# A change to a kernel

A Trainium2 kernel in raw Bass. Each change is traced through the code before it is run; then its result is given, and at the end why.

## The inputs

From the reference program:

~~~python
kernel_name = 'mk_adj_resnorm_d2_adj_512_d1fbb5'
_drawn_inputs = setup_inputs
def setup_inputs(seed: int = 0):
    np.random.seed(seed)
    _w = jnp.asarray
    def _rec_inputs():
        import jax
        import jax.numpy as jnp
        _gk = jax.random.key(seed)
        x = -0.0005207 + 1.001 * jax.random.normal(jax.random.fold_in(_gk, 1), (16, 1024, 512), jnp.float32)
        _a = jax.random.bernoulli(jax.random.fold_in(_gk, 2), 0.015625, (16, 1024, 1024))
        adj = _a.astype(jnp.int32)
        return x, adj
    x, adj = _rec_inputs()
    def _L0_gnn_setup():
        import jax, jax.numpy as jnp
        import numpy as np
        NEG_INF = -1e+30
        NEG_SLOPE = 0.2
        key = jax.random.key(seed)
        k1, k2, k3, k4, k5 = jax.random.split(key, 5)
        B, N, D, H = (2, 2048, 512, 8)
        k = D // H
        return {'x': jax.random.normal(k1, (B, N, D), dtype=jnp.float32), 'A': jax.random.randint(k2, (B, N, N), 0, 2, dtype=jnp.int32), 'W_proj': jax.random.normal(k3, (D, D), dtype=jnp.float32) * (1.0 / np.sqrt(D)), 'W_att': jax.random.normal(k4, (H, 2 * k), dtype=jnp.float32) * (1.0 / np.sqrt(2 * k)), 'b_att': jax.random.normal(k5, (H,), dtype=jnp.float32) * 0.01}
    _L0_gnn_all = _L0_gnn_setup()
    _L0_gnn_in = {k: v for k, v in _L0_gnn_all.items() if k in ('W_proj', 'W_att', 'b_att', )}
    del _L0_gnn_all
    def _L1_gnn_setup():
        import jax, jax.numpy as jnp
        import numpy as np
        NEG_INF = -9000000000000000.0
        ALPHA = 0.2
        key = jax.random.key(seed)
        k1, k2, k3, k4, k5 = jax.random.split(key, 5)
        B, N, F_in, F_out, H = (4, 2048, 512, 64, 8)
        x = jax.random.normal(k1, (B, N, F_in), dtype=jnp.float32)
        adj = jax.random.randint(k2, (B, N, N), 0, 2, dtype=jnp.int32)
        W = jax.random.normal(k3, (H, F_in, F_out), dtype=jnp.float32) * (1.0 / np.sqrt(F_in))
        a1 = jax.random.normal(k4, (H, F_out), dtype=jnp.float32) * (1.0 / np.sqrt(2 * F_out))
        a2 = jax.random.normal(k5, (H, F_out), dtype=jnp.float32) * (1.0 / np.sqrt(2 * F_out))
        return {'x': x, 'adj': adj, 'W': W, 'a1': a1, 'a2': a2}
    _L1_gnn_all = _L1_gnn_setup()
    _L1_gnn_in = {k: v for k, v in _L1_gnn_all.items() if k in ('W', 'a1', 'a2', )}
    del _L1_gnn_all
    return {
        "x": x,
        "adj": adj,
        "L0_gnn_W_proj": _L0_gnn_in["W_proj"],
        "L0_gnn_W_att": _L0_gnn_in["W_att"],
        "L0_gnn_b_att": _L0_gnn_in["b_att"],
        "L1_gnn_W": _L1_gnn_in["W"],
        "L1_gnn_a1": _L1_gnn_in["a1"],
        "L1_gnn_a2": _L1_gnn_in["a2"],
    }
def setup_inputs(seed=0):
    import zlib
    import numpy as np
    out = dict(_drawn_inputs(seed))
    spreads = {}
    factors = {'L0_gnn_b_att': 64.0}
    for name, (base, spread) in spreads.items():
        noise = np.random.default_rng([zlib.crc32(name.encode()), seed]).standard_normal(out[name].shape)
        drawn = base * np.exp(spread * noise) if base else spread * noise
        out[name] = jnp.asarray(drawn.astype(out[name].dtype))
    for name, factor in factors.items():
        out[name] = (out[name] * factor).astype(out[name].dtype)
    return out
~~~

## The kernel

This version passes the check below. Parts that the changes do not touch are left out, as marked.

~~~python
import numpy as np
import concourse.bass as bass
from concourse import mybir
from contextlib import ExitStack
fp32 = mybir.dt.float32
bf16 = mybir.dt.bfloat16
fp8 = mybir.dt.float8e4
int32 = mybir.dt.int32
ALU = mybir.AluOpType
ACT = mybir.ActivationFunctionType
AX = mybir.AxisListType
P = 128
B, N, D = 16, 1024, 512
H, K = 8, 64
T = N // P
F = D // P
KD = K + 1
PARTS = 3
W3 = PARTS * KD
UNITS = 2 * B
SLOPE = 0.2
EPS = 1e-5
EDGE = 2.0 ** -6
SIGN_TO_EDGE = 4
CHUNK = 2
NCHUNK = T // CHUNK
HALF = T // 2
assert H * K == D
def gat_two_layers(nc, x, adj, W0, att0, b0, W1, a1, a2, ident_in, select_in, out):
    ctx = ExitStack()
    with ctx:
        def sb(name, shape, dt):
            return ctx.enter_context(nc.sbuf_tensor(name, shape, dt))
        def pb(name, shape, dt):
            return ctx.enter_context(nc.psum_tensor(name, shape, dt))
        def sem(name):
            return ctx.enter_context(nc.semaphore(name))
# ... lines 38 to 41 left out
        weight = [sb(f"weight{l}", [P, F, D], fp32) for l in range(2)]
        score_w = [sb(f"score_w{l}", [P, F, 2 * H], fp32) for l in range(2)]
        score_b = sb("score_b", [P, 2, 2 * H], fp32)
        half_neg = sb("half_neg", [P, HALF], fp32)
        xs = [sb(f"xs{p}", [P, T, D], fp32) for p in range(2)]
        mask = [sb(f"mask{p}", [P, T, N], fp8) for p in range(2)]
        adj_rows = sb("adj_rows", [P, 2, N], bf16)
# ... lines 49 to 66 left out
        y_parts = [sb(f"y_parts{k}", [P, 2, T, PARTS, KD], bf16) for k in range(2)]
        sums = [sb(f"sums{k}", [P, T, 2, KD], fp32) for k in range(2)]
        den = [sb(f"den{k}", [P, 3, T], fp32) for k in range(2)]
        o = sb("o", [P, T, D], fp32)
        stats = sb("stats", [P, T, 6], fp32)
        mv = sb("mv", [P, T, 2], fp32)
        rstd = sb("rstd", [P, T], fp32)
        staged = sb("staged", [P, 2, 2, D], fp32)
        s_ps = [pb(f"s_ps{k}", [P, N], fp32) for k in range(2)]
        acc = [pb(f"acc{k}", [P, 512], fp32) for k in range(2)]
        misc = pb("misc", [P, 512], fp32)
        misc_b = misc[:, :].bitcast(bf16).rearrange("p (t n) -> p t n", t=T)
        wide = pb("wide", [P, 512], fp32)
        const_in = sem("const_in")
        w_in = sem("w_in")
        att_in = sem("att_in")
        x_in = [[sem(f"x_in{p}{k}") for k in range(2)] for p in range(2)]
        adj_in = [sem(f"adj_in{k}") for k in range(2)]
        out_stored = [sem(f"out_stored{k}") for k in range(2)]
        setup_dve = sem("setup_dve")
# ... lines 87 to 93 left out
        mask_ps = sem("mask_ps")
# ... lines 95 to 100 left out
        exps = sem("exps")
        mean_copied = sem("mean_copied")
        rounded = sem("rounded")
        acc_read = sem("acc_read")
        neg_made = sem("neg_made")
        edges = sem("edges")
        rest = sem("rest")
        sd_copied = sem("sd_copied")
        mask_copied = sem("mask_copied")
        guard = sem("guard")
        sT_made = sem("sT_made")
        sT_copied = sem("sT_copied")
        dens = sem("dens")
        residual = sem("residual")
        normed = sem("normed")
        applied = sem("applied")
        scaled = sem("scaled")
        combined = sem("combined")
        summed = sem("summed")
        rstds = sem("rstds")
        GUARD = 6
        def wait(eng, s, value):
            if not isinstance(value, int) or value > 0:
                eng.wait_ge(s, value)
        def stand_apart(eng):
            eng.sem_inc(passed, 1)
        def phases(eng, phase):
            phase(-1, 3)
            phase(0, 0)
            loops = B // 2 - 1
            with eng.Fori(0, loops) as i:
                for phi in (1, 2, 3):
                    phase(i, phi)
                phase(i + 1, 0)
            for phi in (1, 2, 3):
                phase(loops, phi)
            phase(loops + 1, 0)
        def parts_of(pair, phi):
            if not isinstance(pair, int):
                return True, True, True
            u = 4 * pair + phi
            return 0 <= u < UNITS, u + 1 < UNITS, u - 1 >= 0
        def next_phase(pair, phi):
            return (pair, phi + 1) if phi < 3 else (pair + 1, 0)
        def prev_phase(pair, phi):
            return (pair, phi - 1) if phi > 0 else (pair - 1, 3)
        def graph_of(pair, phi):
            return 2 * pair + phi % 2
        def mask_graph(pair, phi):
            return graph_of(*next_phase(pair, phi)) if phi in (0, 3) else None
        mask_jobs = {0: (2, 5), 1: (2, 5), 2: (0,), 3: (0,), 4: (0,), 5: (0,)}
        prep_heads = (2, 3, 4, 5)
        def mask_tile(h, it):
            at = [(a, b) for a in sorted(mask_jobs) for b in mask_jobs[a]]
            return at.index((h, it)) if (h, it) in at else None
        def heads_ahead(pair, phi, h):
            attn, prep, _ = parts_of(pair, phi)
            if h < H - 1:
                return (pair, phi, h + 1) if attn else None
            return (*next_phase(pair, phi), 0) if prep else None
        def head_behind(pair, phi, h):
            attn, _, ends = parts_of(pair, phi)
            if h > 0:
                return (pair, phi, h - 1) if attn else None
            return (*prev_phase(pair, phi), H - 1) if ends else None
        def unit(pair, phi):
            return 4 * pair + phi
        block = ctx.enter_context(nc.Block())
        @block.sync
        def _(sp):
# ... lines 171 to 178 left out
                             v.rearrange("(a h) o -> a h o", a=1).to_broadcast([P, H, K])).then_inc(att_in, 16)
            sp.dma_start(score_b[:, 0, 0:H], b0.rearrange("(a h) -> a h", a=1).to_broadcast([P, H]))\
              .then_inc(att_in, 16)
            def load_x(g, p, half):
                tiles = slice(half * HALF, (half + 1) * HALF)
                src = x[bass.ds(g, 1)].rearrange("a (t p) d -> p (a t) d", p=P)
                sp.dma_start(xs[p][:, tiles, :], src[:, tiles, :]).then_inc(x_in[p][half], 16)
            for half in range(2):
                load_x(0, 0, half)
            def phase(pair, phi):
                attn, prep, ends = parts_of(pair, phi)
                done = T * unit(*prev_phase(pair, phi))
                g = graph_of(*prev_phase(pair, phi))
                final = ends and phi in (0, 3)
                for k in range(T // 2):
                    if final:
                        wait(sp, applied, done + 2 * (k + 1))
                        dst = out[bass.ds(g, 1)].rearrange("a (t p) d -> p (a t) d", p=P)
                        sp.dma_start(dst[:, 2 * k:2 * k + 2, :], staged[:, k % 2, :, :])\
                          .then_inc(out_stored[k % 2], 16)
                    if k % 2 == 1 and prep and attn and phi in (0, 3):
                        load_x(mask_graph(pair, phi), (phi + 1) % 2, k // 2)
            phases(sp, phase)
            for k in range(2):
                sp.wait_ge(out_stored[k], 16 * (2 * B + 1))
        @block.gpsimd
        def _(pool):
            def load_adj(g, it):
                src = adj[bass.ds(g, 1)].rearrange("a (t p) j -> p (a t) j", p=P)
                pool.dma_start(adj_rows[:, it % 2, :], src[:, it, :]).then_inc(adj_in[it % 2], 16)
# ... lines 209 to 214 left out
            def scale_head(pair, phi, h):
                u, q = unit(pair, phi), phi % 2
                g = H * u + h
                if h == 0:
                    pool.wait_ge(exps, u + 1)
                    pool.wait_ge(h_copied, T * (u + 1))
                for k in range(2):
                    wait(pool, rest, 4 * g - 1 + k)
                    factor = uvpq[q][:, 2 + k, :, h:h + 1].to_broadcast([P, T, KD])
                    nc.gpsimd.tensor_tensor(y[:, k], h_ones[q][:, :, h, :], factor, ALU.mult).then_inc(scaled, 1)
            def combine_head(pair, phi, h):
                u, q = unit(pair, phi), phi % 2
                g = H * u + h
                s, r = sums[h % 2], den[h % 2]
                pool.wait_ge(acc_read, T * (g + 1))
                for k in range(2):
                    factor = uvpq[q][:, k, :, h:h + 1].to_broadcast([P, T, KD])
                    nc.gpsimd.tensor_tensor(s[:, :, k, :], s[:, :, k, :], factor, ALU.mult).then_inc(combined, 1)
                pool.wait_ge(combined, 6 * g + 2)
                nc.gpsimd.tensor_tensor(s[:, :, 0, :], s[:, :, 0, :], s[:, :, 1, :], ALU.add).then_inc(combined, 1)
                oh, fill = o[:, :, h * K:(h + 1) * K], s[:, :, 1, 0:K]
                pool.wait_ge(dens, 3 * g + 3)
                if h == 0:
                    wait(pool, residual, T * u)
                    pool.wait_ge(mean_copied, u + 1)
                nc.gpsimd.tensor_tensor(fill, r[:, 0:1, :].rearrange("p a t -> p t a").to_broadcast([P, T, K]),
                                        h_mean[q][:, h:h + 1, :].to_broadcast([P, T, K]), ALU.mult)\
                  .then_inc(combined, 1)
                nc.gpsimd.tensor_tensor(oh, s[:, :, 0, 0:K],
                                        r[:, 2:3, :].rearrange("p a t -> p t a").to_broadcast([P, T, K]), ALU.mult)\
                  .then_inc(combined, 1)
                pool.wait_ge(combined, 6 * g + 5)
                nc.gpsimd.tensor_tensor(oh, oh, fill, ALU.add).then_inc(combined, 1)
            def rstd_half(pair, phi, half):
                u = unit(pair, phi)
                tiles = slice(half * HALF, (half + 1) * HALF)
                pool.wait_ge(normed, 2 * (T * u + HALF * (half + 1)))
                stand_apart(pool)
                nc.gpsimd.tensor_scalar(rstd[:, tiles], mv[:, tiles, 1], EPS, None, ALU.add).then_inc(rstds, 1)
                pool.wait_ge(rstds, 4 * u + 2 * half + 1)
                nc.gpsimd.tensor_tensor(rstd[:, tiles], rstd[:, tiles], half_neg[:, :], ALU.pow).then_inc(rstds, 1)
            def sum_tile(pair, phi, t):
                u, q = unit(pair, phi), phi % 2
                if t == 0:
                    return
                pool.wait_ge(h_copied, T * u + t + 1)
                if t == 1:
                    wait(pool, mean_ps, u)
                else:
                    pool.wait_ge(summed, (T - 1) * u + t - 1)
                first = h_ones[q][:, 0, :, 0:K] if t == 1 else h_sum[:, :].rearrange("p (h o) -> p h o", h=H)
                nc.gpsimd.tensor_tensor(h_sum[:, :].rearrange("p (h o) -> p h o", h=H), first,
                                        h_ones[q][:, t, :, 0:K], ALU.add).then_inc(summed, 1)
            def phase(pair, phi):
                attn, prep, ends = parts_of(pair, phi)
                if phi == 1 and not (isinstance(pair, int) and pair == B // 2 - 1):
                    pool.wait_ge(mask_ps, T * (2 * pair + 2))
                    for it in range(2):
                        load_adj(2 * pair + 2, it)
                for h in range(H):
                    ahead, behind = heads_ahead(pair, phi, h), head_behind(pair, phi, h)
                    if ahead:
                        scale_head(*ahead)
                    if behind:
                        combine_head(*behind)
                    if ends and h in (1, 2):
                        rstd_half(*prev_phase(pair, phi), h - 1)
                    if prep and h in prep_heads:
                        for k in range(2):
                            sum_tile(*next_phase(pair, phi), 2 * (h - prep_heads[0]) + k)
                    if prep and phi in (0, 3):
                        g = mask_graph(pair, phi)
                        for it in mask_jobs.get(h, ()):
                            t = mask_tile(h, it)
                            if t < T - 2 or phi == 3:
                                pool.wait_ge(mask_ps, T * g + t + 1)
                                load_adj(g if t < T - 2 else g + 1, (t + 2) % T)
            phases(pool, phase)
        @block.scalar
        def _(act):
            def sign_tile(pair, phi, h, t):
                u, q = unit(pair, phi), phi % 2
                g = H * u + h
                if t == 0:
                    act.wait_ge(s_rows, g + 1)
                    act.wait_ge(sd_copied, T * (u + 1))
                    wait(act, attended, T * (g - 1))
                    stand_apart(act)
                nc.scalar.activation(neg[h % 2][:, t, :], s_ps[h % 2][:, :], ACT.Sign,
                                     bias=sd[q][:, t, H + h:H + h + 1], saturate=False).then_inc(signed, 1)
            def round_part(pair, phi, h, part, k):
                g = H * unit(pair, phi) + h
                if part == 0:
                    act.wait_ge(scaled, 2 * g + k + 1)
                else:
                    act.wait_ge(rest, 4 * g + k + 1)
                nc.scalar.activation(y_parts[h % 2][:, k, :, part, :], y[:, k], ACT.Copy).then_inc(rounded, 1)
            def copy_xT(pair, phi, t):
                n = T * unit(pair, phi) + t
                act.wait_ge(xT_ps, n + 1)
                wait(act, sd_ps, n - 1)
                nc.scalar.activation(xT[:, t % 2], misc[:, :].rearrange("p (k n) -> p k n", k=F), ACT.Copy)\
                  .then_inc(xT_copied, 1)
            def copy_h(pair, phi, t):
                act.wait_ge(h_ps, T * unit(pair, phi) + t + 1)
                nc.scalar.activation(h_ones[phi % 2][:, t, :, 0:K], wide[:, :].rearrange("p (h o) -> p h o", h=H),
                                     ACT.Copy).then_inc(h_copied, 1)
            def phase(pair, phi):
                _, prep, _ = parts_of(pair, phi)
                nxt = next_phase(pair, phi)
                for h in range(H):
                    ahead = heads_ahead(pair, phi, h)
                    for t in range(T):
                        if h == 6 and t == 6 and prep:
                            act.wait_ge(guard, GUARD * (unit(*nxt) + 1))
                            nc.scalar.activation(uvpq[nxt[1] % 2][:, :, :, :], args[:, :, :, :], ACT.Exp)\
                              .then_inc(exps, 1)
                        if ahead:
                            sign_tile(*ahead, t)
                            if t in (1, 2, 4, 6):
                                round_part(*ahead, *{1: (0, 0), 2: (0, 1), 4: (1, 0), 6: (1, 1)}[t])
                        if prep and h in prep_heads and t in (1, 3, 5, 7):
                            tile = 2 * (h - prep_heads[0]) + t // 4
                            (copy_xT if t in (1, 5) else copy_h)(*nxt, tile)
                    if h == 7 and prep:
                        act.wait_ge(mean_ps, unit(*nxt) + 1)
                        nc.scalar.activation(h_mean[nxt[1] % 2][:, :, :],
                                             wide[:, :].rearrange("p (h o) -> p h o", h=H), ACT.Copy,
                                             scale=1.0 / N).then_inc(mean_copied, 1)
# ... lines 344 to 346 left out
        def _(dve):
# ... lines 348 to 378 left out
            def make_edges(pair, phi, h, c):
                g = H * unit(pair, phi) + h
                tiles = slice(c * CHUNK, (c + 1) * CHUNK)
                n32, p32, m32 = (b[:, tiles, :].bitcast(int32) for b in (neg[h % 2], pos[h % 2], mask[phi % 2]))
                dve.wait_ge(signed, T * g + CHUNK * (c + 1))
                nc.vector.scalar_tensor_tensor(n32, n32, SIGN_TO_EDGE, m32, ALU.logical_shift_right,
                                               ALU.bitwise_and).then_inc(neg_made, 1)
                dve.wait_ge(neg_made, NCHUNK * g + c + 1)
                nc.vector.tensor_tensor(p32, n32, m32, ALU.bitwise_xor).then_inc(edges, 1)
            def split_y(pair, phi, h, part, k):
                g = H * unit(pair, phi) + h
                yp = y_parts[h % 2]
                dve.wait_ge(rounded, 4 * g + 2 * part + k + 1)
                dst = y[:, k] if part == 0 else yp[:, k, :, 2, :]
                nc.vector.tensor_tensor(dst, y[:, k], yp[:, k, :, part, :], ALU.subtract).then_inc(rest, 1)
# ... lines 394 to 402 left out
            def add_residual(pair, phi, t):
                u, p = unit(pair, phi), phi % 2
                if t == 0:
                    dve.wait_ge(combined, 6 * H * (u + 1))
                if phi < 2:
                    nc.vector.scalar_tensor_tensor(xs[p][:, t, :], o[:, t, :], 0.0, xs[p][:, t, :], ALU.max, ALU.add)\
                      .then_inc(residual, 1)
                else:
                    nc.vector.tensor_tensor(xs[p][:, t, :], o[:, t, :], xs[p][:, t, :], ALU.add).then_inc(residual, 1)
            def norm_tile(pair, phi, t):
                n = T * unit(pair, phi) + t
                dve.wait_ge(residual, n + 1)
                nc.vector.bn_stats(stats[:, t, :], xs[phi % 2][:, t, :]).then_inc(normed, 1)
                dve.wait_ge(normed, 2 * n + 1)
                stand_apart(dve)
                nc.vector.bn_aggr(mv[:, t, :], stats[:, t, :]).then_inc(normed, 1)
            def apply_tile(pair, phi, t):
                u, p = unit(pair, phi), phi % 2
                dst = xs[p][:, t, :] if phi < 2 else staged[:, t // 2 % 2, t % 2, :]
                if t % HALF == 0:
                    dve.wait_ge(rstds, 4 * u + 2 * (t // HALF + 1))
                if phi >= 2 and t % 2 == 0:
                    wait(dve, out_stored[t // 2 % 2], 16 * (2 * graph_of(pair, phi) + t // 4 + 1))
                nc.vector.tensor_scalar(dst, xs[p][:, t, :], mv[:, t, 0:1], rstd[:, t:t + 1], ALU.subtract, ALU.mult)\
                  .then_inc(applied, 1)
            def copy_sd(pair, phi, t):
                u = unit(pair, phi)
                dve.wait_ge(sd_ps, T * u + t + 1)
                nc.vector.tensor_tensor(sd[phi % 2][:, t, :], misc[:, 0:2 * H], score_b[:, phi // 2, :], ALU.add)\
                  .then_inc(sd_copied, 1)
            def copy_mask(g, p, it):
                dve.wait_ge(mask_ps, T * g + it + 1)
                stand_apart(dve)
                nc.vector.tensor_scalar(mask[p][:, :, it * P:(it + 1) * P], misc_b, 0.0, EDGE, ALU.is_gt, ALU.mult, saturate=False)\
                  .then_inc(mask_copied, 1)
# ... lines 438 to 471 left out
            def copy_sT(pair, phi):
                dve.wait_ge(sT_ps, unit(pair, phi) + 1)
                nc.vector.tensor_copy(sT[phi % 2][:, :].rearrange("p (t n) -> p t n", t=T), misc_b)\
                  .then_inc(sT_copied, 1)
            def phase(pair, phi):
                attn, prep, ends = parts_of(pair, phi)
                nxt, prv = next_phase(pair, phi), prev_phase(pair, phi)
                for h in range(H):
                    ahead, behind = heads_ahead(pair, phi, h), head_behind(pair, phi, h)
                    for it in range(T):
                        if attn:
                            read_acc(pair, phi, h, it)
                        if prep and phi in (0, 3) and mask_tile(h, it) is not None:
                            copy_mask(mask_graph(pair, phi), (phi + 1) % 2, mask_tile(h, it))
                        if ahead and it in (2, 3, 5, 7):
                            split_y(*ahead, *{2: (0, 0), 3: (0, 1), 5: (1, 0), 7: (1, 1)}[it])
                        if ahead and it % 2 == 1:
                            make_edges(*ahead, it // 2)
                        if behind and it == 6:
                            denominators(*behind)
                        if ends:
                            if h == 1 and it < HALF:
                                for k in range(2):
                                    add_residual(*prv, 2 * it + k)
                            if h == 1 and it >= HALF:
                                norm_tile(*prv, it - HALF)
                            if h == 2 and it < HALF:
                                norm_tile(*prv, it + HALF)
                            if h in (2, 3) and it in (0, 1):
                                for k in range(2):
                                    apply_tile(*prv, HALF * (h - 2) + 2 * it + k)
                        if prep and h in prep_heads and it in (3, 7):
                            copy_sd(*nxt, 2 * (h - prep_heads[0]) + it // 4)
                        if prep and h == 6:
                            if it == 0:
                                guard_a(*nxt)
                            if it == 2:
                                guard_b(*nxt)
                            if it == 4:
                                guard_c(*nxt)
                            if it == 6:
                                copy_sT(*nxt)
            phases(dve, phase)
        @block.tensor
        def _(pe):
# ... lines 517 to 526 left out
            def attend(pair, phi, h, it):
                g = H * unit(pair, phi) + h
                n = T * g + it
                wait(pe, acc_read, n - 1)
                if it == 0:
                    pe.wait_ge(rest, 4 * g + 4)
                stand_apart(pe)
                cols = slice(it * P, (it + 1) * P)
                for k, edge in enumerate((pos[h % 2], neg[h % 2])):
# ... lines 536 to 543 left out
            def transpose_mask(g, it):
                pe.wait_ge(adj_in[it % 2], 16 * (T // 2 * g + it // 2 + 1))
                for t in range(T):
                    last = nc.tensor.transpose(misc_b[:, t, :], adj_rows[:, it % 2, t * P:(t + 1) * P], ident_b[:, :])
                last.then_inc(mask_ps, 1)
            def transpose_x(pair, phi, t):
                u, p = unit(pair, phi), phi % 2
                if phi < 2:
                    if t % HALF == 0:
                        pe.wait_ge(x_in[p][t // HALF], 16 * (pair + 1))
                else:
                    pe.wait_ge(applied, T * (u - 2) + t + 1)
                for k in range(F):
                    last = nc.tensor.transpose(misc[:, k * P:(k + 1) * P], xs[p][:, t, k * P:(k + 1) * P], ident[:, :])
                last.then_inc(xT_ps, 1)
            def project(pair, phi, t):
                u, l = unit(pair, phi), phi // 2
                n = T * u + t
                pe.wait_ge(xT_copied, n + 1)
                if t == 0:
                    wait(pe, mean_copied, u)
                else:
                    pe.wait_ge(h_copied, n)
                for k in range(F):
                    last = nc.tensor.matmul(wide[:, :], xT[:, t % 2, k, :], weight[l][:, k, :],
                                            start=(k == 0), stop=(k == F - 1))
                last.then_inc(h_ps, 1)
                for k in range(F):
                    last = nc.tensor.matmul(misc[:, 0:2 * H], xT[:, t % 2, k, :], score_w[l][:, k, :],
                                            start=(k == 0), stop=(k == F - 1))
                last.then_inc(sd_ps, 1)
            def phase(pair, phi):
                attn, prep, ends = parts_of(pair, phi)
                nxt = next_phase(pair, phi)
                u = unit(*nxt)
                empty = (sT_copied, u)
                for h in range(H):
                    ahead = heads_ahead(pair, phi, h)
                    if ahead and attn:
                        rows_of_s(*ahead)
                    for it in range(T):
                        if attn:
                            attend(pair, phi, h, it)
                        if not prep:
                            continue
                        if phi in (0, 3) and mask_tile(h, it) is not None:
                            wait(pe, *empty)
                            g, mt = mask_graph(pair, phi), mask_tile(h, it)
                            transpose_mask(g, mt)
                            empty = (mask_copied, T * g + mt + 1)
                        if h in prep_heads and it in (1, 3, 4, 6):
                            t = 2 * (h - prep_heads[0]) + it // 4
                            if it in (1, 4):
                                wait(pe, *empty)
                                transpose_x(*nxt, t)
                            else:
                                project(*nxt, t)
                                empty = (sd_copied, T * u + t + 1)
                        if h == 6 and it == 1:
                            wait(pe, *empty)
                            pe.wait_ge(guard, GUARD * u + 1)
                            nc.tensor.transpose(misc[:, 0:P], d_max[:, :], ident[:, :]).then_inc(guard_ps, 1)
                        if h == 6 and it == 3:
# ... lines 607 to 612 left out
                            for t in range(T):
                                last = nc.tensor.transpose(misc_b[:, t, :], s_parts[:, t, :], ident_b[:, :])
                            last.then_inc(sT_ps, 1)
                        if h == 7 and it == 3:
                            pe.wait_ge(summed, (T - 1) * (u + 1))
                            pe.wait_ge(h_copied, T * (u + 1))
                            nc.tensor.matmul(wide[:, :], ones[:, :], h_sum[:, :], start=True, stop=True)\
                              .then_inc(mean_ps, 1)
# ... lines 621 to 624 left out
def kernel(x, adj, L0_gnn_W_proj, L0_gnn_W_att, L0_gnn_b_att, L1_gnn_W, L1_gnn_a1, L1_gnn_a2):
# ... lines 626 to 638 left out
    aps = [nc.dram_tensor(f"in_{n}", a.shape, mybir.dt.from_np(a.dtype), kind="ExternalInput").ap()
           for n, a in ins.items()]
    out = nc.dram_tensor("out_x", (B, N, D), fp32, kind="ExternalOutput").ap()
# ... lines 642 to 645 left out
~~~

## The check

Each version is built for the chip and then run in the instruction-level simulator with its race detector on. The run must end, and the outputs must be finite and agree with the reference within bounds. A version can fail by a data race, a semaphore race, a deadlock, NaN or inf, wrong values, a read of memory that it has not written, or a refusal by the build. The simulator fills memory that was never written with NaN and refuses most reads of bytes that still belong to an earlier tile.

## Change 1, to the kernel above

~~~diff
--- before.py
+++ after.py
@@ -24,7 +24,8 @@
 SIGN_TO_EDGE = 4
 CHUNK = 2
 NCHUNK = T // CHUNK
-HALF = T // 2
+PAIR = 2
+PAIRS = T // PAIR
 assert H * K == D
 def gat_two_layers(nc, x, adj, W0, att0, b0, W1, a1, a2, ident_in, select_in, out):
     ctx = ExitStack()
@@ -42,7 +43,7 @@
         weight = [sb(f"weight{l}", [P, F, D], fp32) for l in range(2)]
         score_w = [sb(f"score_w{l}", [P, F, 2 * H], fp32) for l in range(2)]
         score_b = sb("score_b", [P, 2, 2 * H], fp32)
-        half_neg = sb("half_neg", [P, HALF], fp32)
+        half_neg = sb("half_neg", [P, PAIR], fp32)
         xs = [sb(f"xs{p}", [P, T, D], fp32) for p in range(2)]
         mask = [sb(f"mask{p}", [P, T, N], fp8) for p in range(2)]
         adj_rows = sb("adj_rows", [P, 2, N], bf16)
@@ -71,6 +72,7 @@
         stats = sb("stats", [P, T, 6], fp32)
         mv = sb("mv", [P, T, 2], fp32)
         rstd = sb("rstd", [P, T], fp32)
+        shift = sb("shift", [P, T], fp32)
         staged = sb("staged", [P, 2, 2, D], fp32)
         s_ps = [pb(f"s_ps{k}", [P, N], fp32) for k in range(2)]
         acc = [pb(f"acc{k}", [P, 512], fp32) for k in range(2)]
@@ -80,7 +82,7 @@
         const_in = sem("const_in")
         w_in = sem("w_in")
         att_in = sem("att_in")
-        x_in = [[sem(f"x_in{p}{k}") for k in range(2)] for p in range(2)]
+        x_in = [[sem(f"x_in{p}{k}") for k in range(PAIRS)] for p in range(2)]
         adj_in = [sem(f"adj_in{k}") for k in range(2)]
         out_stored = [sem(f"out_stored{k}") for k in range(2)]
         setup_dve = sem("setup_dve")
@@ -101,6 +103,7 @@
         exps = sem("exps")
         mean_copied = sem("mean_copied")
         rounded = sem("rounded")
+        applied = sem("applied")
         acc_read = sem("acc_read")
         neg_made = sem("neg_made")
         edges = sem("edges")
@@ -113,8 +116,8 @@
         dens = sem("dens")
         residual = sem("residual")
         normed = sem("normed")
-        applied = sem("applied")
         scaled = sem("scaled")
+        rest_v = sem("rest_v")
         combined = sem("combined")
         summed = sem("summed")
         rstds = sem("rstds")
@@ -148,11 +151,11 @@
             return 2 * pair + phi % 2
         def mask_graph(pair, phi):
             return graph_of(*next_phase(pair, phi)) if phi in (0, 3) else None
-        mask_jobs = {0: (2, 5), 1: (2, 5), 2: (0,), 3: (0,), 4: (0,), 5: (0,)}
-        prep_heads = (2, 3, 4, 5)
-        def mask_tile(h, it):
-            at = [(a, b) for a in sorted(mask_jobs) for b in mask_jobs[a]]
-            return at.index((h, it)) if (h, it) in at else None
+        MASK_AT = [(0, 1), (0, 5), (2, 1), (3, 2), (4, 2), (4, 7), (5, 5), (6, 7)]
+        TURN_AT = [(2, 4), (3, 0), (3, 3), (3, 6), (4, 0), (4, 3), (5, 0), (5, 3)]
+        PROJECT_AT = [(2, 6), (3, 2), (3, 5), (3, 7), (4, 2), (4, 5), (5, 2), (5, 5)]
+        def job(places, h, it):
+            return places.index((h, it)) if (h, it) in places else None
         def heads_ahead(pair, phi, h):
             attn, prep, _ = parts_of(pair, phi)
             if h < H - 1:
@@ -179,25 +182,25 @@
                              v.rearrange("(a h) o -> a h o", a=1).to_broadcast([P, H, K])).then_inc(att_in, 16)
             sp.dma_start(score_b[:, 0, 0:H], b0.rearrange("(a h) -> a h", a=1).to_broadcast([P, H]))\
               .then_inc(att_in, 16)
-            def load_x(g, p, half):
-                tiles = slice(half * HALF, (half + 1) * HALF)
+            def load_x(g, p, k):
+                tiles = slice(k * PAIR, (k + 1) * PAIR)
                 src = x[bass.ds(g, 1)].rearrange("a (t p) d -> p (a t) d", p=P)
-                sp.dma_start(xs[p][:, tiles, :], src[:, tiles, :]).then_inc(x_in[p][half], 16)
-            for half in range(2):
-                load_x(0, 0, half)
+                sp.dma_start(xs[p][:, tiles, :], src[:, tiles, :]).then_inc(x_in[p][k], 16)
+            for k in range(PAIRS):
+                load_x(0, 0, k)
             def phase(pair, phi):
                 attn, prep, ends = parts_of(pair, phi)
                 done = T * unit(*prev_phase(pair, phi))
                 g = graph_of(*prev_phase(pair, phi))
                 final = ends and phi in (0, 3)
-                for k in range(T // 2):
+                for k in range(PAIRS):
                     if final:
                         wait(sp, applied, done + 2 * (k + 1))
                         dst = out[bass.ds(g, 1)].rearrange("a (t p) d -> p (a t) d", p=P)
                         sp.dma_start(dst[:, 2 * k:2 * k + 2, :], staged[:, k % 2, :, :])\
                           .then_inc(out_stored[k % 2], 16)
-                    if k % 2 == 1 and prep and attn and phi in (0, 3):
-                        load_x(mask_graph(pair, phi), (phi + 1) % 2, k // 2)
+                    if prep and attn and phi in (0, 3):
+                        load_x(mask_graph(pair, phi), (phi + 1) % 2, k)
             phases(sp, phase)
             for k in range(2):
                 sp.wait_ge(out_stored[k], 16 * (2 * B + 1))
@@ -219,20 +222,29 @@
                     pool.wait_ge(exps, u + 1)
                     pool.wait_ge(h_copied, T * (u + 1))
                 for k in range(2):
-                    wait(pool, rest, 4 * g - 1 + k)
+                    wait(pool, rest, 3 * g - 1 + k)
                     factor = uvpq[q][:, 2 + k, :, h:h + 1].to_broadcast([P, T, KD])
                     nc.gpsimd.tensor_tensor(y[:, k], h_ones[q][:, :, h, :], factor, ALU.mult).then_inc(scaled, 1)
-            def combine_head(pair, phi, h):
+            def rest_of_v(pair, phi, h):
+                g = H * unit(pair, phi) + h
+                pool.wait_ge(rounded, 4 * g + 1)
+                nc.gpsimd.tensor_tensor(y[:, 0], y[:, 0], y_parts[h % 2][:, 0, :, 0, :], ALU.subtract)\
+                  .then_inc(rest_v, 1)
+            def combine_sums(pair, phi, h):
                 u, q = unit(pair, phi), phi % 2
                 g = H * u + h
-                s, r = sums[h % 2], den[h % 2]
+                s = sums[h % 2]
                 pool.wait_ge(acc_read, T * (g + 1))
                 for k in range(2):
                     factor = uvpq[q][:, k, :, h:h + 1].to_broadcast([P, T, KD])
                     nc.gpsimd.tensor_tensor(s[:, :, k, :], s[:, :, k, :], factor, ALU.mult).then_inc(combined, 1)
                 pool.wait_ge(combined, 6 * g + 2)
                 nc.gpsimd.tensor_tensor(s[:, :, 0, :], s[:, :, 0, :], s[:, :, 1, :], ALU.add).then_inc(combined, 1)
-                oh, fill = o[:, :, h * K:(h + 1) * K], s[:, :, 1, 0:K]
+            def divide_sums(pair, phi, h):
+                u, q = unit(pair, phi), phi % 2
+                g = H * u + h
+                s, r = sums[h % 2], den[h % 2]
+                o_h, fill = o[:, :, h * K:(h + 1) * K], s[:, :, 1, 0:K]
                 pool.wait_ge(dens, 3 * g + 3)
                 if h == 0:
                     wait(pool, residual, T * u)
@@ -240,19 +252,22 @@
                 nc.gpsimd.tensor_tensor(fill, r[:, 0:1, :].rearrange("p a t -> p t a").to_broadcast([P, T, K]),
                                         h_mean[q][:, h:h + 1, :].to_broadcast([P, T, K]), ALU.mult)\
                   .then_inc(combined, 1)
-                nc.gpsimd.tensor_tensor(oh, s[:, :, 0, 0:K],
+                nc.gpsimd.tensor_tensor(o_h, s[:, :, 0, 0:K],
                                         r[:, 2:3, :].rearrange("p a t -> p t a").to_broadcast([P, T, K]), ALU.mult)\
                   .then_inc(combined, 1)
                 pool.wait_ge(combined, 6 * g + 5)
-                nc.gpsimd.tensor_tensor(oh, oh, fill, ALU.add).then_inc(combined, 1)
-            def rstd_half(pair, phi, half):
-                u = unit(pair, phi)
-                tiles = slice(half * HALF, (half + 1) * HALF)
-                pool.wait_ge(normed, 2 * (T * u + HALF * (half + 1)))
+                nc.gpsimd.tensor_tensor(o_h, o_h, fill, ALU.add).then_inc(combined, 1)
+            def rstd_pair(pair, phi, k):
+                n = PAIRS * unit(pair, phi) + k
+                tiles = slice(k * PAIR, (k + 1) * PAIR)
+                pool.wait_ge(normed, 2 * PAIR * (n + 1))
                 stand_apart(pool)
                 nc.gpsimd.tensor_scalar(rstd[:, tiles], mv[:, tiles, 1], EPS, None, ALU.add).then_inc(rstds, 1)
-                pool.wait_ge(rstds, 4 * u + 2 * half + 1)
+                nc.gpsimd.tensor_scalar(shift[:, tiles], mv[:, tiles, 0], -1.0, None, ALU.mult).then_inc(rstds, 1)
+                pool.wait_ge(rstds, 4 * n + 1)
                 nc.gpsimd.tensor_tensor(rstd[:, tiles], rstd[:, tiles], half_neg[:, :], ALU.pow).then_inc(rstds, 1)
+                pool.wait_ge(rstds, 4 * n + 3)
+                nc.gpsimd.tensor_tensor(shift[:, tiles], shift[:, tiles], rstd[:, tiles], ALU.mult).then_inc(rstds, 1)
             def sum_tile(pair, phi, t):
                 u, q = unit(pair, phi), phi % 2
                 if t == 0:
@@ -273,22 +288,31 @@
                         load_adj(2 * pair + 2, it)
                 for h in range(H):
                     ahead, behind = heads_ahead(pair, phi, h), head_behind(pair, phi, h)
+                    norm = prev_phase(pair, phi) if ends and h == 2 else None
                     if ahead:
                         scale_head(*ahead)
+                    if norm:
+                        rstd_pair(*norm, 1)
                     if behind:
-                        combine_head(*behind)
-                    if ends and h in (1, 2):
-                        rstd_half(*prev_phase(pair, phi), h - 1)
-                    if prep and h in prep_heads:
-                        for k in range(2):
-                            sum_tile(*next_phase(pair, phi), 2 * (h - prep_heads[0]) + k)
-                    if prep and phi in (0, 3):
-                        g = mask_graph(pair, phi)
-                        for it in mask_jobs.get(h, ()):
-                            t = mask_tile(h, it)
-                            if t < T - 2 or phi == 3:
-                                pool.wait_ge(mask_ps, T * g + t + 1)
-                                load_adj(g if t < T - 2 else g + 1, (t + 2) % T)
+                        combine_sums(*behind)
+                    if ahead:
+                        rest_of_v(*ahead)
+                    if norm:
+                        rstd_pair(*norm, 2)
+                    if behind:
+                        divide_sums(*behind)
+                    if norm:
+                        rstd_pair(*norm, 3)
+                    if ends and h == 1:
+                        rstd_pair(*prev_phase(pair, phi), 0)
+                    for it in range(T):
+                        if prep and job(PROJECT_AT, h, it) is not None:
+                            sum_tile(*next_phase(pair, phi), job(PROJECT_AT, h, it))
+                        t = job(MASK_AT, h, it)
+                        if prep and phi in (0, 3) and t is not None and (t < T - 2 or phi == 3):
+                            g = mask_graph(pair, phi)
+                            pool.wait_ge(mask_ps, T * g + t + 1)
+                            load_adj(g if t < T - 2 else g + 1, (t + 2) % T)
             phases(pool, phase)
         @block.scalar
         def _(act):
@@ -306,8 +330,10 @@
                 g = H * unit(pair, phi) + h
                 if part == 0:
                     act.wait_ge(scaled, 2 * g + k + 1)
+                elif k == 0:
+                    act.wait_ge(rest_v, g + 1)
                 else:
-                    act.wait_ge(rest, 4 * g + k + 1)
+                    act.wait_ge(rest, 3 * g + 1)
                 nc.scalar.activation(y_parts[h % 2][:, k, :, part, :], y[:, k], ACT.Copy).then_inc(rounded, 1)
             def copy_xT(pair, phi, t):
                 n = T * unit(pair, phi) + t
@@ -319,23 +345,41 @@
                 act.wait_ge(h_ps, T * unit(pair, phi) + t + 1)
                 nc.scalar.activation(h_ones[phi % 2][:, t, :, 0:K], wide[:, :].rearrange("p (h o) -> p h o", h=H),
                                      ACT.Copy).then_inc(h_copied, 1)
+            def apply_tile(pair, phi, t):
+                u, p = unit(pair, phi), phi % 2
+                k = t // PAIR
+                dst = xs[p][:, t, :] if phi < 2 else staged[:, k % 2, t % PAIR, :]
+                if t % PAIR == 0:
+                    act.wait_ge(rstds, 4 * (PAIRS * u + k + 1))
+                if phi >= 2 and t % PAIR == 0:
+                    act.wait_ge(out_stored[k % 2], 16 * (2 * graph_of(pair, phi) + k // 2 + 1))
+                nc.scalar.activation(dst, xs[p][:, t, :], ACT.Identity, bias=shift[:, t:t + 1], scale=rstd[:, t:t + 1])\
+                  .then_inc(applied, 1)
+            SIGNS = {0: (0, 1), 1: (2,), 2: (3,), 3: (4,), 4: (5,), 5: (6,), 6: (7,)}
+            ROUND = {1: (0, 0), 2: (0, 1), 4: (1, 0), 5: (1, 1)}
+            APPLY = {(2, 1): 0, (2, 3): 1, (2, 6): 2, (3, 0): 3}
             def phase(pair, phi):
-                _, prep, _ = parts_of(pair, phi)
+                _, prep, ends = parts_of(pair, phi)
                 nxt = next_phase(pair, phi)
                 for h in range(H):
                     ahead = heads_ahead(pair, phi, h)
-                    for t in range(T):
-                        if h == 6 and t == 6 and prep:
+                    for it in range(T):
+                        if h == 6 and it == 6 and prep:
                             act.wait_ge(guard, GUARD * (unit(*nxt) + 1))
                             nc.scalar.activation(uvpq[nxt[1] % 2][:, :, :, :], args[:, :, :, :], ACT.Exp)\
                               .then_inc(exps, 1)
                         if ahead:
-                            sign_tile(*ahead, t)
-                            if t in (1, 2, 4, 6):
-                                round_part(*ahead, *{1: (0, 0), 2: (0, 1), 4: (1, 0), 6: (1, 1)}[t])
-                        if prep and h in prep_heads and t in (1, 3, 5, 7):
-                            tile = 2 * (h - prep_heads[0]) + t // 4
-                            (copy_xT if t in (1, 5) else copy_h)(*nxt, tile)
+                            for t in SIGNS.get(it, ()):
+                                sign_tile(*ahead, t)
+                            if it in ROUND:
+                                round_part(*ahead, *ROUND[it])
+                        if ends and (h, it) in APPLY:
+                            for k in range(PAIR):
+                                apply_tile(*prev_phase(pair, phi), PAIR * APPLY[h, it] + k)
+                        if prep and job(TURN_AT, h, it) is not None:
+                            copy_xT(*nxt, job(TURN_AT, h, it))
+                        if prep and job(PROJECT_AT, h, it) is not None:
+                            copy_h(*nxt, job(PROJECT_AT, h, it))
                     if h == 7 and prep:
                         act.wait_ge(mean_ps, unit(*nxt) + 1)
                         nc.scalar.activation(h_mean[nxt[1] % 2][:, :, :],
@@ -416,15 +460,6 @@
                 dve.wait_ge(normed, 2 * n + 1)
                 stand_apart(dve)
                 nc.vector.bn_aggr(mv[:, t, :], stats[:, t, :]).then_inc(normed, 1)
-            def apply_tile(pair, phi, t):
-                u, p = unit(pair, phi), phi % 2
-                dst = xs[p][:, t, :] if phi < 2 else staged[:, t // 2 % 2, t % 2, :]
-                if t % HALF == 0:
-                    dve.wait_ge(rstds, 4 * u + 2 * (t // HALF + 1))
-                if phi >= 2 and t % 2 == 0:
-                    wait(dve, out_stored[t // 2 % 2], 16 * (2 * graph_of(pair, phi) + t // 4 + 1))
-                nc.vector.tensor_scalar(dst, xs[p][:, t, :], mv[:, t, 0:1], rstd[:, t:t + 1], ALU.subtract, ALU.mult)\
-                  .then_inc(applied, 1)
             def copy_sd(pair, phi, t):
                 u = unit(pair, phi)
                 dve.wait_ge(sd_ps, T * u + t + 1)
@@ -473,6 +508,9 @@
                 dve.wait_ge(sT_ps, unit(pair, phi) + 1)
                 nc.vector.tensor_copy(sT[phi % 2][:, :].rearrange("p (t n) -> p t n", t=T), misc_b)\
                   .then_inc(sT_copied, 1)
+            SPLIT = {2: (0, 1), 5: (1, 0), 6: (1, 1)}
+            EDGES = {1: 0, 3: 1, 4: 2, 6: 3}
+            NORM = {(1, 5): 0, (2, 0): 1, (2, 2): 2, (2, 4): 3}
             def phase(pair, phi):
                 attn, prep, ends = parts_of(pair, phi)
                 nxt, prv = next_phase(pair, phi), prev_phase(pair, phi)
@@ -481,27 +519,22 @@
                     for it in range(T):
                         if attn:
                             read_acc(pair, phi, h, it)
-                        if prep and phi in (0, 3) and mask_tile(h, it) is not None:
-                            copy_mask(mask_graph(pair, phi), (phi + 1) % 2, mask_tile(h, it))
-                        if ahead and it in (2, 3, 5, 7):
-                            split_y(*ahead, *{2: (0, 0), 3: (0, 1), 5: (1, 0), 7: (1, 1)}[it])
-                        if ahead and it % 2 == 1:
-                            make_edges(*ahead, it // 2)
+                        if ahead and it in SPLIT:
+                            split_y(*ahead, *SPLIT[it])
+                        if ahead and it in EDGES:
+                            make_edges(*ahead, EDGES[it])
                         if behind and it == 6:
                             denominators(*behind)
-                        if ends:
-                            if h == 1 and it < HALF:
-                                for k in range(2):
-                                    add_residual(*prv, 2 * it + k)
-                            if h == 1 and it >= HALF:
-                                norm_tile(*prv, it - HALF)
-                            if h == 2 and it < HALF:
-                                norm_tile(*prv, it + HALF)
-                            if h in (2, 3) and it in (0, 1):
-                                for k in range(2):
-                                    apply_tile(*prv, HALF * (h - 2) + 2 * it + k)
-                        if prep and h in prep_heads and it in (3, 7):
-                            copy_sd(*nxt, 2 * (h - prep_heads[0]) + it // 4)
+                        if ends and h == 1 and it < PAIRS:
+                            for k in range(PAIR):
+                                add_residual(*prv, PAIR * it + k)
+                        if ends and (h, it) in NORM:
+                            for k in range(PAIR):
+                                norm_tile(*prv, PAIR * NORM[h, it] + k)
+                        if prep and phi in (0, 3) and job(MASK_AT, h, it) is not None:
+                            copy_mask(mask_graph(pair, phi), (phi + 1) % 2, job(MASK_AT, h, it))
+                        if prep and job(PROJECT_AT, h, it) is not None:
+                            copy_sd(*nxt, job(PROJECT_AT, h, it))
                         if prep and h == 6:
                             if it == 0:
                                 guard_a(*nxt)
@@ -529,7 +562,7 @@
                 n = T * g + it
                 wait(pe, acc_read, n - 1)
                 if it == 0:
-                    pe.wait_ge(rest, 4 * g + 4)
+                    pe.wait_ge(rest, 3 * g + 3)
                 stand_apart(pe)
                 cols = slice(it * P, (it + 1) * P)
                 for k, edge in enumerate((pos[h % 2], neg[h % 2])):
@@ -549,8 +582,8 @@
             def transpose_x(pair, phi, t):
                 u, p = unit(pair, phi), phi % 2
                 if phi < 2:
-                    if t % HALF == 0:
-                        pe.wait_ge(x_in[p][t // HALF], 16 * (pair + 1))
+                    if t % PAIR == 0:
+                        pe.wait_ge(x_in[p][t // PAIR], 16 * (pair + 1))
                 else:
                     pe.wait_ge(applied, T * (u - 2) + t + 1)
                 for k in range(F):
@@ -576,7 +609,7 @@
                 attn, prep, ends = parts_of(pair, phi)
                 nxt = next_phase(pair, phi)
                 u = unit(*nxt)
-                empty = (sT_copied, u)
+                empty = (mask_copied, T * (2 * pair + 1 + phi)) if phi < 2 else (sT_copied, u)
                 for h in range(H):
                     ahead = heads_ahead(pair, phi, h)
                     if ahead and attn:
@@ -586,19 +619,13 @@
                             attend(pair, phi, h, it)
                         if not prep:
                             continue
-                        if phi in (0, 3) and mask_tile(h, it) is not None:
+                        if job(TURN_AT, h, it) is not None:
                             wait(pe, *empty)
-                            g, mt = mask_graph(pair, phi), mask_tile(h, it)
-                            transpose_mask(g, mt)
-                            empty = (mask_copied, T * g + mt + 1)
-                        if h in prep_heads and it in (1, 3, 4, 6):
-                            t = 2 * (h - prep_heads[0]) + it // 4
-                            if it in (1, 4):
-                                wait(pe, *empty)
-                                transpose_x(*nxt, t)
-                            else:
-                                project(*nxt, t)
-                                empty = (sd_copied, T * u + t + 1)
+                            transpose_x(*nxt, job(TURN_AT, h, it))
+                        if job(PROJECT_AT, h, it) is not None:
+                            t = job(PROJECT_AT, h, it)
+                            project(*nxt, t)
+                            empty = (sd_copied, T * u + t + 1)
                         if h == 6 and it == 1:
                             wait(pe, *empty)
                             pe.wait_ge(guard, GUARD * u + 1)
@@ -613,6 +640,12 @@
                             for t in range(T):
                                 last = nc.tensor.transpose(misc_b[:, t, :], s_parts[:, t, :], ident_b[:, :])
                             last.then_inc(sT_ps, 1)
+                            empty = (sT_copied, u + 1)
+                        if phi in (0, 3) and job(MASK_AT, h, it) is not None:
+                            g, t = mask_graph(pair, phi), job(MASK_AT, h, it)
+                            wait(pe, *empty)
+                            transpose_mask(g, t)
+                            empty = (mask_copied, T * g + t + 1)
                         if h == 7 and it == 3:
                             pe.wait_ge(summed, (T - 1) * (u + 1))
                             pe.wait_ge(h_copied, T * (u + 1))
~~~

### Trace

1. The hunks in order.
 - `HALF` becomes `PAIR = 2`, `PAIRS = 4`. `half_neg` shrinks to `[P, 2]`, and `shift` `[P, T]` fp32 is added (32 bytes per partition).
 - `x_in` grows to 2 by 4 semaphores, `applied` moves, and `rest_v` is new.
 - `mask_jobs`, `prep_heads` and `mask_tile` give way to `MASK_AT`, `TURN_AT`, `PROJECT_AT` and `job`.
 - SP loads `xs` in pairs of tiles.
 - Pool: `rest` is counted by 3 per head, `rest_of_v` is new, combine is split in two, `rstd_pair` also makes `shift`, and the order in `phase` changes.
 - ACT: the waits of `round_part` change, `apply_tile` arrives, and there are new tables for signs, rounding and applies.
 - DVE: `apply_tile` leaves, and new tables order `split_y`, `make_edges`, `norm_tile`, `copy_mask` and `copy_sd`.
 - PE: `attend` waits `3 * g + 3`, `transpose_x` waits by pair, `empty` starts differently, and mask transposes move to after projection and the sT transposes.

2. Space and build. Growth is 24 bytes of SBUF per partition and five semaphores, with no change in PSUM. `ACT.Identity` with `[P, 1]` fp32 bias and scale is the ScalarE form func(scale * in + bias). Pool's new operands (`shift`, `mv`, `y_parts`) lie in SBUF, so the ban on GpSimd in PSUM is not touched. Whether left-out lines still name `HALF` cannot be seen and is not guessed at.

3. Loads of x. `load_x(0, 0, k)` runs for k = 0..3, each raising its own `x_in[0][k]` by 16. `transpose_x` for t = 0 waits `x_in[0][0] >= 16 * (pair + 1)` = 16, and for t = 2 `x_in[0][1]`. Later loads are one per semaphore per pair. In phase (pair, 3) the load goes to `xs[0]`, after `wait(sp, applied, done + 2 * (k + 1))` on unit (pair, 2), which used `xs[0]`. The pair of tiles overwritten is exactly the pair applied.

4. The count of `rest`. `SPLIT` gives three increments per head: (0,1) makes 3g+1, (1,0) makes 3g+2, (1,1) makes 3g+3. `scale_head` waits `3 * g - 1` before overwriting `y[:, 0]`, which is split (1,0) of head g-1. It waits 3g for `y[:, 1]`, which is split (1,1). Both counts fit. For ACT's part (1,1) the wait 3g+1 is the subtraction into `y[:, 1]`, and part (1,0) waits `rest_v` g+1. `rest_of_v` itself waits `rounded >= 4 * g + 1`, and that rounding had waited for `scaled`.

5. The norm. `NORM` handles two tiles per place, so `normed` reaches 2·2·(n+1), the value `rstd_pair` waits for. `rstds` has four increments per pair, and `apply_tile` waits `4 * (PAIRS * u + k + 1)`, which includes the final `shift` product. The waits that left with DVE's `apply_tile` (`rstds`, `out_stored`) reappear on ACT. For graph 0, `out_stored >= 16` needs an initial increment; the closing wait `16 * (2 * B + 1)` counts one extra, though its issuing line is not shown.

6. The start value of `empty`. At the start of (pair, 0) the last user of `misc` was mask tile 7 of graph 2·pair, giving `mask_copied` T·(2·pair+1). For (pair, 1) it was graph 2·pair+1, giving T·(2·pair+2). The formula `T * (2 * pair + 1 + phi)` gives both. Phases 2 and 3 follow a phase whose last use is sT, as does `(sT_copied, u)`. In (-1, 3), u = 0 and `wait` skips.

7. The new places share some slots: (3, 2) is in `MASK_AT` (tile 3) and in `PROJECT_AT` (tile 1). (4, 2) is mask 4 with project 4, and (5, 5) is mask 6 with project 7. Previously mask places were at it = 0, 2, 5 and projections at 3 and 6, so none coincided. Does each engine take the two jobs in the same order?
 - PE: `project(*nxt, t)`, then `empty = (sd_copied, T * u + t + 1)`, and later in the same slot `wait(pe, *empty)` and `transpose_mask(g, t)`. Projection first, then a wait for its copy, then the mask.
 - DVE: `copy_mask(...)` comes first, then `copy_sd(...)`. Mask first.
 The orders differ.

8. The prologue `phase(-1, 3)` by hand: attn false, prep true, u = unit(0, 0) = 0, g = `mask_graph(-1, 3)` = 0. DVE has no heads ahead for h < 7.
 - (0,1), (0,5), (2,1): masks 0, 1, 2. `mask_ps` = 3, `mask_copied` = 3. Pool reloads rows after each `mask_ps`, so mask 3's rows arrive.
 - (2,4): transpose x tile 0 after `mask_copied >= 3`; ACT copies it.
 - (2,6): project 0, `sd_ps` = 1. DVE's `copy_sd` makes `sd_copied` = 1, and ACT's `copy_h` makes `h_copied` = 1.
 - (3,0): PE waits `sd_copied >= 1`, which is met, and transposes tile 1. ACT's `copy_xT` waits `xT_ps >= 2` and its `sd_ps` wait of 0 is skipped. `xT_copied` = 2.
 - (3,2): PE runs project 1 with `xT_copied >= 2` and `h_copied >= 1` both met; `sd_ps` = 2. `empty` is (`sd_copied`, 2), so PE stands at `sd_copied >= 2` with the value 1.
 - (3,2) on DVE: `copy_mask(0, 0, 3)` begins with `dve.wait_ge(mask_ps, T * g + it + 1)`, that is `mask_ps >= 4`, with the value 3.

9. Can anything else release either side? `mask_ps` is raised only by `last.then_inc(mask_ps, 1)` in `transpose_mask`, which PE reaches after its wait. `sd_copied` rises in `copy_sd`, behind the blocked wait on DVE's stream. The printed lines hold no other increment of either. A sequencer's wait is in its own stream and VectorE's queue is strict FIFO, as the Trainium skill's PSUM page says, so `copy_sd` cannot overtake. The cycle has no dependence on timing.

10. Other consumers at that moment: ACT can finish `copy_h(1)` and then waits for `xT_ps >= 3`. Pool can do `sum_tile(1)` once `h_copied` is 2 and then stands at `mask_ps >= 4`. Neither touches the cycle.

11. Accesses before that point: each reuse of `misc` follows `mask_copied`, `sd_copied` or `xT_copied`, and `wide` is reused after `h_copied`. `xT` for the two tiles uses slots 0 and 1. No unordered access shows in the prologue up to (3,2), and the attention, rounding and apply changes have not started. The left-out parts of `attend`, `read_acc`, `denominators` and the guards are not reached either.

12. Weighing. The counts of `rest`, `rstds`, `x_in` and the initial `empty` hold. The opposite order of mask and projection at (3, 2) is met in the first phase on every schedule: PE is expected to wait for `sd_copied` 2 while DVE waits for `mask_ps` 4. The same crossing waits at (4, 2) and (5, 5). The forecast is a deadlock before any output is stored.

Verdict before the run: it deadlocks (chance of passing: 2 in 100).

### Result

The version deadlocked.

~~~text
DeadlockException: Deadlock detected!
simulate(): machine quiescent with 5 timeline(s) still parked — deadlock:
  Core 0: PE waits for DVE, DVE waits for PE.
  The program has branches, so an instruction said to be still to come may never run.
  Core 0: PE is stuck at I-10557 (EventSemaphore, just before kernel.py:580): sd_copied (Sem138) is 1 and must be >= 2. DVE I-5180 (TensorTensor, kernel.py:466) would add 1, but comes 2 instructions after I-5177, where DVE is stuck; 62 more instructions would add to it.
  Core 0: DVE is stuck at I-5177 (EventSemaphore, just before kernel.py:471): mask_ps (Sem123) is 3 and must be >= 4. PE I-10565 (Matmult, kernel.py:580) would add 1, but comes 8 instructions after I-10557, where PE is stuck; 28 more instructions would add to it.
  Core 0: PL is stuck at I-238 (DMACopy, kernel.py:211): mask_ps (Sem123) is 3 and must be >= 4. PE I-10565 (Matmult, kernel.py:580) would add 1, but comes 8 instructions after I-10557, where PE is stuck; 28 more instructions would add to it.
  Core 0: ACT is stuck at I-2787 (EventSemaphore, just before kernel.py:342): xT_ps (Sem120) is 2 and must be >= 3. PE I-10571 (Matmult, kernel.py:590) would add 1, but comes 13 instructions after I-10557, where PE is stuck; 61 more instructions would add to it.
  Core 0: SP is stuck at I-23215 (FusedRegOps, just before kernel.py:200): applied (Sem133) is 0 and must be >= 18. ACT I-3151 (Activation, kernel.py:356) would add 1, but comes 220 instructions after I-2787, where ACT is stuck; 63 more instructions would add to it.
~~~

## Trying a fix

Steps 7 to 9 found it: PE needs `sd_copied` 2 (is 1), DVE `mask_ps` 4 (is 3). DVE must copy scores first. Mask tile 7, moved to (6, 7), also loses its ordering before head 0's `make_edges` at (7, 1); that needs a wait on `mask_copied`.

~~~diff
--- before.py
+++ after.py
@@ -425,4 +425,6 @@
                 tiles = slice(c * CHUNK, (c + 1) * CHUNK)
                 n32, p32, m32 = (b[:, tiles, :].bitcast(int32) for b in (neg[h % 2], pos[h % 2], mask[phi % 2]))
+                if h == 0 and c == 0:
+                    dve.wait_ge(mask_copied, T * (graph_of(pair, phi) + 1))
                 dve.wait_ge(signed, T * g + CHUNK * (c + 1))
                 nc.vector.scalar_tensor_tensor(n32, n32, SIGN_TO_EDGE, m32, ALU.logical_shift_right,
@@ -532,8 +534,8 @@
                             for k in range(PAIR):
                                 norm_tile(*prv, PAIR * NORM[h, it] + k)
+                        if prep and job(PROJECT_AT, h, it) is not None:
+                            copy_sd(*nxt, job(PROJECT_AT, h, it))
                         if prep and phi in (0, 3) and job(MASK_AT, h, it) is not None:
                             copy_mask(mask_graph(pair, phi), (phi + 1) % 2, job(MASK_AT, h, it))
-                        if prep and job(PROJECT_AT, h, it) is not None:
-                            copy_sd(*nxt, job(PROJECT_AT, h, it))
                         if prep and h == 6:
                             if it == 0:
~~~

DVE now copies scores before the mask at (3, 2), (4, 2) and (5, 5), the order in which PE fills `misc`. The added wait needs `T * (graph + 1)` mask copies, all issued earlier on DVE, so it cannot block; in phases 2 and 3 it is already met. No space or count changes. The remaining risk is a hazard in the attention or apply schedule, which the deadlock kept from running, or in left-out lines. Chance of passing: 83 in 100.

The patched version passed the check.

The pass confirms the two hunks together; the patched version was not run on a chip. The patch cures the deadlock by giving DVE PE's order. The added wait was not tested alone, so the need for it is not proven. In phases 2 and 3 it is already met and could be confined to `phi < 2`. It gives up only the start of head 0's edges before the last mask copy completes; the change's tables stay. Swapping the two jobs on PE instead would not be enough. The mask transposes would then overwrite `misc` with no wait for the `xT_copied` of the tile just transposed, and `project` writes its scores there with no wait for `mask_copied`.

## Why change 1 failed

Two engines that hand one buffer back and forth must take its jobs in one order: PE fills `misc`, so DVE must drain it in PE's order. Before the change mask places had it = 0, 2, 5 and PE projected at it = 3, 6, so the jobs never shared a slot.

A second rule, argued from the code and not shown by a message, concerns mask tile 7. A DVE read of what DVE wrote needs a wait or an explicit drain; the DRAIN after every DVE op does not make it safe, as the Trainium skill's VectorE page says. Before the change tile 7 was copied at (5, 0). PE waited for `mask_copied` before `transpose_x` at (5, 1), ACT's `copy_xT` waited for `xT_ps`, and the later signs carried that order to `make_edges` through `signed`. At (6, 7) no such chain is printed, and part of the lines between is left out, so the patch gives `make_edges` its own wait.

A chip would hang too (not run): each engine works through its stream in order, VectorE's queue is strict FIFO by the Trainium skill's PSUM page, and its hang guide names unsatisfiable semaphore waits as a cause.

The trace in hindsight. The forecast was right, and by the real cause. Steps 7 and 8 decided it, and they hold. Step 10's places for ACT and Pool also match the message. Step 5 rests on a left-out line for the initial `out_stored` increment, which the deadlocked run did not test. That run did not exercise the counts of `rest` and `rstds` in steps 4 and 5 either; the patched version ran with them unchanged and passed. Step 11 stops at (3, 2), so the ordering of `mask` reads later in the phase was left unexamined; the patched version adds a wait there.

To carry over. When a schedule table moves two jobs that share one PSUM buffer into the same slot, compare the order in which the producing and the draining engine take them, and run that slot once with semaphore values. When it moves a job later, check which wait had ordered its result before the reader.
